# A change to a kernel

A Trainium2 kernel in raw Bass. Each change is traced through the code before it is run; then its result is given, and at the end why.

## The inputs

The reference program's inputs, by name, type and shape:

~~~text
L0_attn_hidden_states: float32 [4, 256, 512]
L0_attn_Wq: float32 [512, 4096]
L0_attn_bq: float32 [4096]
L0_attn_Wk: float32 [512, 4096]
L0_attn_bk: float32 [4096]
L0_attn_Wv: float32 [512, 4096]
L0_attn_bv: float32 [4096]
L0_attn_Wo: float32 [4096, 512]
L0_attn_bo: float32 [512]
L0_attn_gq: float32 [4096]
L0_attn_gk: float32 [4096]
L0_ffn_lora_A: float32 [8, 16, 512]
L0_ffn_lora_B: float32 [8, 512, 16]
L0_ffn_W: float32 [512, 512]
L0_ffn_bias: float32 [512]
L0_ffn_lora_weights: float32 [8]
L0_c: float32 [4, 512]
L0_wmod: float32 [512, 3072]
~~~

## The kernel

This version passes the check below. Parts that the changes do not touch are left out, as marked.

~~~python
import concourse.bass as bass
from concourse import mybir
from concourse.alu_op_type import AluOpType as ALU
from contextlib import ExitStack
F32 = mybir.dt.float32
F32R = mybir.dt.float32r
ACT = mybir.ActivationFunctionType
AX = mybir.AxisListType
B, S, D = 4, 256, 512
H, HD = 32, 128
INNER = H * HD
T = B * S
P = 128
KT = D // P
NT = T // P
QT = S // P
HALF = T // 2
NG = H // 2
UNITS = 2 * B
NU = NG * UNITS
LN_EPS, RMS_EPS = 1e-5, 1e-6
SOFTMAX_SCALE = HD ** -0.5
NR, RANK = 8, 16
LORA_SCALE = 2.0
PARTS = ((0, 0), (0, 1), (1, 0))
SA, CA, GA, SB, CB, GB = range(6)
LAST_PAIR = {0: (0, 1), 1: (2, 3), 2: (4, 5)}
def after(eng, sem, n):
    if isinstance(n, int) and n <= 0:
        return
    eng.wait_ge(sem, n)
# ... lines 32 to 36 left out
def adaln_block(nc, x, wq, bq, wk, bk, wv, bv, wo, bo, gq, gk, lora_a, lora_b, w_ffn, b_ffn,
                lora_w, c, wmod, out):
    ctx = ExitStack()
    with ctx:
        def sb(name, shape, dt=F32):
            return ctx.enter_context(nc.sbuf_tensor(name, shape, dt))
        def sem(name):
            return ctx.enter_context(nc.semaphore(name))
        qk_dram = nc.dram_tensor("qk_spill", [H, 2, P, T], F32, kind="Internal").ap()
        gate_dram = nc.dram_tensor("gate_rows", [2, B, D], F32, kind="Internal").ap()
        hT = [sb("hT_hi", [P, KT, T], F32R), sb("hT_lo", [P, KT, T], F32R)]
        attn = sb("attn", [P, NT, D])
        v = [sb("v_hi", [P, NT, 2 * HD], F32R), sb("v_lo", [P, NT, 2 * HD], F32R)]
        wv_raw = sb("wv_raw", [P, KT, 2 * HD])
        wvs = [sb("wv_hi", [P, KT, 2 * HD], F32R), sb("wv_lo", [P, KT, 2 * HD], F32R)]
        wo_raw = sb("wo_raw", [P, 2, D])
        wos = [sb("wo_hi", [P, 2, D], F32R), sb("wo_lo", [P, 2, D], F32R)]
        qk_raw = sb("qk_raw", [P, 2, 2, T])
        qks = [sb("qk_hi", [P, 2, 2, T], F32R), sb("qk_lo", [P, 2, 2, T], F32R)]
        prob = sb("prob", [P, 2, QT, S])
        pT = [sb("pT_hi", [P, 2, QT, S], F32R), sb("pT_lo", [P, 2, QT, S], F32R)]
        oT = [sb("oT_hi", [P, 2, T], F32R), sb("oT_lo", [P, 2, T], F32R)]
        rk = sb("rk", [P, T])
        wstage = sb("wstage", [P, 4096])
        ident = sb("ident", [P, P])
        ones = sb("ones", [P, P])
# ... lines 63 to 69 stand in the diff
        stats = sb("stats", [P, NT, 6])
        mv = sb("mv", [P, NT, 2])
        norm = sb("norm", [P, 4, NT])
        rms = sb("rms", [P, 4, 2 * NT])
        qscale = sb("qscale", [P, 2, NT])
        rowmax = sb("rowmax", [P, 2, QT])
        negmax = sb("negmax", [P, 2, QT])
        rowsum = sb("rowsum", [P, 2, QT])
        rowinv = sb("rowinv", [P, 2, QT])
        lora_coef = sb("lora_coef", [P, 2])
        gate_row = sb("gate_row", [B, 2, D])
        gate_sign = sb("gate_sign", [B, 2, D])
        w_raw = wstage[:, 0:2048].rearrange("p (j w k n) -> p j w k n", j=2, w=2, k=KT)
        ws = [t[:, :, :, 0:D].rearrange("p j w (k n) -> p j w k n", k=KT) for t in qks]
        square = attn[:, 0:4, :]
        sumsq = attn[:, 4:8, :]
        x_sb = qk_raw[:, :, :, :].rearrange("p j w t -> p (j w t)").rearrange("p (n d) -> p n d", n=NT)
        wmod_a = attn[:, :, :].rearrange("p n d -> p (n d)").rearrange("p (k m) -> p k m", k=KT)
        wmod_b = wstage[:, :].rearrange("p (k m) -> p k m", k=KT)
        h_tmp = [prob[:, n, :, :].rearrange("p q s -> p (q s)") for n in range(2)] + [
            rk[:, n * HALF:(n + 1) * HALF] for n in range(2)]
        ffn_raw = qk_raw[:, 0, :, :].rearrange("p w t -> p (w t)").rearrange("p (o d) -> p o d", o=KT)
        lora_a_raw = qk_raw[:, 1, 0, 0:D]
        lora_b_raw = qk_raw[:, 1, 0, D:2 * D]
        ffnT = [t[:, 0, :, :].rearrange("p w t -> p (w t)").rearrange("p (k o) -> p k o", k=KT) for t in qks]
        aT = [t[:, :, :].rearrange("p k n -> p (k n)")[:, 0:D] for t in wvs]
        bT = [t[:, :, :].rearrange("p k n -> p (k n)")[:, D:2 * D] for t in wvs]
# ... lines 97 to 101 left out
        bank = [ctx.enter_context(nc.psum_tensor(f"bank{i}", [P, 512], F32)) for i in range(8)]
        s_bank = [bank[0], bank[1]]
        pT_bank = [bank[2], bank[3]]
        o_bank = [bank[4], bank[5]]
        aux_bank = [bank[6], bank[7]]
        x_in = [sem(f"x_in{i}") for i in range(NT // 2)]
        small_in, mod_in = sem("small_in"), sem("mod_in")
# ... lines 109 to 116 stand in the diff
            sem("xn_ready"), sem("hT_mm"), sem("h_affine"), sem("hT_hi_ready"), sem("hT_lo_ready"))
        w_in = [sem("w_in0"), sem("w_in1")]
        w_hi, w_lo = sem("w_hi"), sem("w_lo")
        proj_mm, squared, summed, scaled = sem("proj_mm"), sem("squared"), sem("summed"), sem("scaled")
        spilled = [sem("spilled0"), sem("spilled1")]
        rms_mm, rms_var, rms_root, rms_cols = sem("rms_mm"), sem("rms_var"), sem("rms_root"), sem("rms_cols")
        rk_mm, rk_ready = sem("rk_mm"), sem("rk_ready")
        wv_in, wo_in, bo_in = sem("wv_in"), sem("wo_in"), sem("bo_in")
        wv_hi, wv_lo, wo_hi, wo_lo = sem("wv_hi_done"), sem("wv_lo_done"), sem("wo_hi_done"), sem("wo_lo_done")
        qk_in = [sem("qk_in0"), sem("qk_in1")]
        k_normed, qk_hi, qk_lo = sem("k_normed"), sem("qk_hi_done"), sem("qk_lo_done")
        score_mm, max_done, negmax_done, exp_done, inv_done, prob_ready = (
            sem("score_mm"), sem("max_done"), sem("negmax_done"), sem("exp_done"), sem("inv_done"), sem("prob_ready"))
        pT_mm, pT_hi, pT_lo = sem("pT_mm"), sem("pT_hi_done"), sem("pT_lo_done")
        o_mm, o_hi, o_lo = sem("o_mm"), sem("o_hi_done"), sem("o_lo_done")
        v_mm, v_hi, v_lo = sem("v_mm"), sem("v_hi_done"), sem("v_lo_done")
        wo_mm, attn_added = sem("wo_mm"), sem("attn_added")
        ffn_in, ffn_mm, ffn_hi, ffn_lo = sem("ffn_in"), sem("ffn_mm"), sem("ffn_hi"), sem("ffn_lo")
        gate_stored, gate_in, bias_in, x_again = (
            sem("gate_stored"), sem("gate_in"), sem("bias_in"), [sem(f"x_again{i}") for i in range(B)])
        gate_mm, lora_in = sem("gate_mm"), sem("lora_in")
        gate_ready, gate_w_in = sem("gate_ready"), sem("gate_w_in")
        attn_gated, x_under, last_gated, x_done = sem("attn_gated"), sem("x_under"), sem("last_gated"), sem("x_done")
        var2, root2, xn2, h2_mm, h2_affine, h2_hi, h2_lo = (
            sem("var2"), sem("root2"), sem("xn2"), sem("h2_mm"), sem("h2_affine"), sem("h2_hi"), sem("h2_lo"))
        hl_mm, hl_hi, hl_lo = sem("hl_mm"), sem("hl_hi"), sem("hl_lo")
        bias_gated, x_biased, out_mm, out_gated, out_ready, stored = (
            sem("bias_gated"), sem("x_biased"), sem("out_mm"), sem("out_gated"), sem("out_ready"), sem("stored"))
        x_tiles = x.rearrange("b (q p) d -> p (b q) d", p=P)
        out_tiles = out.rearrange("b (q p) d -> p (b q) d", p=P)
        wmod_t = wmod.rearrange("(k p) m -> p k m", p=P)
# ... lines 148 to 150 left out
        def at(ap, i):
            if isinstance(i, int):
                return ap[i]
            return ap[bass.ds(i, 1)].rearrange("o ... -> (o ...)") if len(ap.shape) == 1 else drop(ap[bass.ds(i, 1)])
        def drop(ap):
            names = "abcdefg"[:len(ap.shape) - 1]
            return ap.rearrange(f"o {' '.join(names)} -> (o {names[0]}) {' '.join(names[1:])}")
# ... lines 158 to 163 stand in the diff
                for w in range(2):
# ... lines 165 to 189 stand in the diff
                last = isinstance(g, int) and g == NG - 1
                if not last:
                    for j in range(2):
                        after(sp, qk_lo, 2 * (2 * g + j) + 2)
                        load_qk(g + 1, j)
                if isinstance(g, int) and g == 0:
                    after(sp, mod_ready, 4)
                    for i, m in enumerate((GA, GB)):
                        sp.dma_start(wmod_b[:, :, i * D:(i + 1) * D], wmod_t[:, :, m * D:(m + 1) * D]).then_inc(gate_w_in, 16)
                if last:
                    after(sp, gate_ready, 2)
                    sp.dma_start(gate_dram.rearrange("g b d -> b g d"), gate_row[:, :, :]).then_inc(gate_stored, 16)
                    sp.wait_ge(gate_stored, 16)
                    for g in range(2):
                        sp.dma_start(gates[:, g], gate_dram[g].rearrange("(a b) d -> a b d", a=1).to_broadcast([P, B, D])).then_inc(gate_in, 16)
            loop_peeled(sp, NG, pair_b)
            after(sp, qk_lo, 2 * (H - 1))
            sp.dma_start(ffn_raw, w_ffn.rearrange("(o p) d -> p o d", p=P)).then_inc(ffn_in, 16)
            after(sp, qk_lo, 2 * H)
            sp.dma_start(lora_a_raw, lora_a.rearrange("n r d -> (n r) d")).then_inc(lora_in, 16)
            for n in range(NR):
                sp.dma_start(lora_b_raw.rearrange("p (o n r) -> p o n r", n=NR, r=RANK)[:, :, n, :],
                             lora_b[n].rearrange("(o p) r -> p o r", p=P)).then_inc(lora_in, 16)
            after(sp, ffn_mm, 6)
            for t in range(0, NT, 2):
                sp.dma_start(x_sb[:, t:t + 2, :], x_tiles[:, t:t + 2, :]).then_inc(x_again[t // 2], 16)
            after(sp, wo_lo, NG)
            sp.dma_start(bias_bc, b_ffn.rearrange("(a d) -> a d", a=1).to_broadcast([P, D])).then_inc(bias_in, 16)
            for t in range(NT):
                after(sp, out_ready, t + 1)
                sp.dma_start(out_tiles[:, t, :], attn[:, t, :]).then_inc(stored, 16)
            sp.wait_ge(stored, 16 * NT)
        @block.gpsimd
        def _(pool):
            nc.gpsimd.memset(ones[:], 1.0).then_inc(ones_ready, 1)
            nc.gpsimd.memset(ident[:], 0.0).then_inc(ident_ready, 1)
            pool.wait_ge(ident_ready, 1)
            nc.gpsimd.affine_select(out=ident[:], in_=ident[:], compare_op=ALU.not_equal, fill=1.0, base=0,
# ... lines 228 to 230 left out
            def pair_a(g):
                for j in range(2):
                    h = 2 * g + j
                    for s in range(4):
                        after(pool, squared, 4 * h + s + 1)
                        after(pool, summed, 4 * h - 4 + s + 1)
                        if isinstance(g, int) and h == 0:
                            nc.gpsimd.tensor_copy(sumsq[:, s], square[:, s]).then_inc(summed, 1)
                        else:
                            nc.gpsimd.tensor_tensor(sumsq[:, s], sumsq[:, s], square[:, s], ALU.add).then_inc(summed, 1)
            def split_lo(dst, raw, hi, done):
                nc.gpsimd.tensor_tensor(dst, raw, hi.bitcast(F32), ALU.subtract).then_inc(done, 1)
# ... lines 243 to 250 stand in the diff
                after(pool, wv_hi, g + 1)
                split_lo(wvs[1][:, :, :], wv_raw[:, :, :], wvs[0][:, :, :], wv_lo)
            def lo_wo(g):
                after(pool, wo_hi, g + 1)
# ... lines 255 to 261 stand in the diff
            def pair_b(g):
                last = isinstance(g, int) and g == NG - 1
                if not last:
                    after(pool, wv_lo, g + 1)
                    pool.dma_start(wv_raw[:, :, :], at(wv_t, g + 1)).then_inc(wv_in, 16)
                    norm_k(g + 1, 0)
                    lo_wv(g + 1)
                    lo_qk(g + 1, 0)
                lo_wo(g)
                if not last:
                    after(pool, wo_lo, g + 1)
                    pool.dma_start(wo_raw[:, :, :], at(wo_t, g + 1)).then_inc(wo_in, 16)
                    norm_k(g + 1, 1)
                    lo_qk(g + 1, 1)
            loop_peeled(pool, NG, pair_b)
            pool.wait_ge(gate_in, 32)
            for t in range(NT):
                pool.wait_ge(attn_added, 8 * (NG - 2) + t + 1)
                nc.gpsimd.tensor_tensor(attn[:, t], attn[:, t], gates[:, 0, t // QT], ALU.mult).then_inc(attn_gated, 1)
            for t in range(NT):
                pool.wait_ge(attn_gated, t + 1)
                pool.wait_ge(x_again[t // 2], 16)
                nc.gpsimd.tensor_tensor(attn[:, t], attn[:, t], x_sb[:, t], ALU.add).then_inc(x_under, 1)
            pool.wait_ge(bias_in, 16)
            for b in range(B):
                after(pool, x_biased, 2 * b - 2)
                nc.gpsimd.tensor_tensor(gb_bias[:, b % 2], gates[:, 1, b], bias_bc, ALU.mult).then_inc(bias_gated, 1)
                pool.wait_ge(bias_gated, b + 1)
                for t in (2 * b, 2 * b + 1):
                    pool.wait_ge(xn2, t + 1)
# ... lines 292 to 307 stand in the diff
                if n == 0:
                    act.wait_ge(mod_ready, 2)
                if n >= 4:
                    act.wait_ge(hT_lo_ready, n - 3)
                for i in range(2):
                    b = 2 * half + i
                    nc.scalar.activation(h_tmp[n % 4][:, i * S:(i + 1) * S], bank[n][:, i * S:(i + 1) * S], ACT.Identity,
                                         scale=mod1[:, 1, k, b:b + 1], bias=mod1[:, 0, k, b:b + 1]).then_inc(h_affine, 1)
            def pair_a(g):
                for j in range(2):
                    h = 2 * g + j
                    for s in range(4):
                        w = s // 2
                        after(act, proj_mm, 4 * h + s + 1)
                        after(act, summed, 4 * h - 4 + s + 1)
                        if s == 0:
                            after(act, vec_now_a, h + 1)
                        nc.scalar.activation(square[:, s], bank[4 * j + s][:, :], ACT.Square,
                                             bias=vec_now[:, j, w:w + 1]).then_inc(squared, 1)
            def hi_copy(dst, src, done):
                nc.scalar.activation(dst, src, ACT.Copy).then_inc(done, 1)
# ... lines 329 to 335 left out
                hi_copy(wos[0][:, :, :], wo_raw[:, :, :], wo_hi)
            def hi_qk(g, j, w):
                h = 2 * g + j
                if w:
                    after(act, k_normed, h + 1)
                else:
# ... lines 342 to 348 stand in the diff
                hi_copy(v[0][:, s, :], aux_bank[s % 2][:, 0:2 * HD], v_hi)
            def exp(g, u, i):
                b = i % B
                after(act, negmax_done, u + 1)
                after(act, pT_mm, u - 1)
                for q in range(QT):
                    t = QT * b + q
                    nc.scalar.activation(prob[:, i % 2, q, :], s_bank[i % 2][:, q * S:(q + 1) * S], ACT.Exp,
                                         scale=qscale[:, 0, t:t + 1], bias=negmax[:, i % 2, q:q + 1],
# ... lines 358 to 365 left out
                if b == 0:
                    after(act, vec_now_b, h + 1)
                nc.scalar.activation(oT[0][:, j, b * S:(b + 1) * S], o_bank[i % 2][:, 0:S], ACT.Identity,
                                     bias=vec_now[:, j, 4:5]).then_inc(o_hi, 1)
            def root(b):
                act.wait_ge(var2, b + 1)
# ... lines 372 to 382 stand in the diff
            for s in range(4, NT):
                hi_v(s, s)
            hi_qk(0, 1, 0)
            hi_qk(0, 1, 1)
            exp(0, 0, 0)
            exp(0, 1, 1)
            hi_pT(0, 0)
            exp(0, 2, 2)
            def pair_b(g):
                first, last = isinstance(g, int) and g == 0, isinstance(g, int) and g == NG - 1
                for i in range(UNITS):
# ... lines 394 to 398 left out
                    if i in (1, 2) and not last:
                        hi_qk(g + 1, 0, i - 1)
                    if i == 4:
                        hi_wo(g)
                    if i in (5, 6) and not last:
                        hi_qk(g + 1, 1, i - 5)
# ... lines 405 to 415 left out
                            root(i - B - 2)
            def hi_ffn(n):
                act.wait_ge(ffn_mm, n + 1)
                ps = aux_bank[n % 2]
                if n < 4:
                    hi_copy(ffnT[0][:, n, :], ps[:, :], ffn_hi)
# ... lines 422 to 428 stand in the diff
                for half in range(2):
                    n = 2 * b + half
                    act.wait_ge(h2_mm, n + 1)
                    after(act, h2_lo, n - 1)
                    for i in range(2):
                        k = 2 * half + i
                        nc.scalar.activation(h2_tmp[:, n % 2, i * S:(i + 1) * S], bank[half][:, i * S:(i + 1) * S],
                                             ACT.Identity, scale=mod2[:, 1, k, b:b + 1],
                                             bias=mod2[:, 0, k, b:b + 1]).then_inc(h2_affine, 1)
                    act.wait_ge(h2_affine, 2 * n + 2)
                    nc.scalar.activation(hT[0][:, 2 * half:2 * half + 2, b * S:(b + 1) * S],
                                         h2_tmp[:, n % 2, :].rearrange("p (k t) -> p k t", k=2), ACT.Copy).then_inc(h2_hi, 1)
            def hi_hl(b):
                act.wait_ge(hl_mm, b + 1)
                hi_copy(hlT[0][:, b * S:(b + 1) * S], bank[2 + b % 2][:, 0:S], hl_hi)
# ... lines 444 to 451 left out
        def _(dve):
            steps = [0]
            def link(ins):
                steps[0] += 1
                ins.then_inc(dve_step, 1)
                dve.wait_ge(dve_step, steps[0])
            def newton(y, var, tmp):
                link(nc.vector.tensor_tensor(tmp, y, y, ALU.mult))
# ... lines 460 to 494 stand in the diff
                after(dve, proj_mm, 4 * (h - 1))
                for w in range(2):
                    nc.vector.tensor_copy(ws[0][:, j, w], w_raw[:, j, w]).then_inc(w_hi, 1)
                for w in range(2):
                    after(dve, w_hi, 2 * h + w + 1)
                    nc.vector.tensor_tensor(ws[1][:, j, w], w_raw[:, j, w], ws[0][:, j, w].bitcast(F32),
                                            ALU.subtract).then_inc(w_lo, 1)
            def take_vectors(h, j, done):
                src = vec[:, :, h:h + 1] if isinstance(h, int) else vec[:, :, bass.ds(h, 1)]
                nc.vector.tensor_scalar(vec_now[:, j, :], src.rearrange("p a o -> p (a o)"), 1.0, None, ALU.mult).then_inc(done, 1)
            split_w(0, 0)
            modulation(mod1, bank[1], 0)
            dve.wait_ge(vec_mm, 1)
            nc.vector.tensor_copy(vec[:, :, :], bank[2][:, 0:5 * H].rearrange("p (a h) -> p a h", a=5)).then_inc(vec_ready, 1)
            dve.wait_ge(vec_ready, 1)
            for n in range(2 * KT):
                half, k = divmod(n, KT)
                dve.wait_ge(h_affine, 2 * n + 2)
                hi = hT[0][:, k, half * HALF:(half + 1) * HALF]
                nc.vector.tensor_copy(hi, h_tmp[n % 4]).then_inc(hT_hi_ready, 1)
                dve.wait_ge(hT_hi_ready, n + 1)
                nc.vector.tensor_tensor(hT[1][:, k, half * HALF:(half + 1) * HALF], h_tmp[n % 4], hi.bitcast(F32),
                                        ALU.subtract).then_inc(hT_lo_ready, 1)
            def pair_a(g):
                for j in range(2):
# ... lines 520 to 522 left out
                    elif not (isinstance(g, int) and g == NG - 1):
# ... lines 524 to 526 left out
                    after(dve, spilled[j], 32 * g)
                    after(dve, vec_now_a, h + 1)
                    for s in range(4):
                        w, half = divmod(s, 2)
                        after(dve, squared, 4 * h + s + 1)
                        nc.vector.tensor_scalar(qk_raw[:, j, w, half * HALF:(half + 1) * HALF], bank[4 * j + s][:, :],
                                                vec_now[:, j, w:w + 1], vec_now[:, j, 2 + w:3 + w],
                                                ALU.add, ALU.mult).then_inc(scaled, 1)
            loop_peeled(dve, NG, pair_a)
            def lo_v(n, s):
                after(dve, v_hi, n + 1)
                nc.vector.tensor_tensor(v[1][:, s, :], aux_bank[s % 2][:, 0:2 * HD], v[0][:, s, :].bitcast(F32),
                                        ALU.subtract).then_inc(v_lo, 1)
            for s in range(2):
                lo_v(s, s)
            dve.wait_ge(rms_mm, 1)
            nc.vector.tensor_scalar(rms[:, 0, :], bank[2][:, 0:2 * NT], 1.0 / INNER, RMS_EPS, ALU.mult, ALU.add).then_inc(rms_var, 1)
            dve.wait_ge(rms_root, 1)
            link(nc.vector.reciprocal(rms[:, 2, :], rms[:, 1, :]))
            newton(rms[:, 2, :], rms[:, 0, :], rms[:, 3, :]).then_inc(rms_cols, 1)
            dve.wait_ge(rms_cols, 1)
            nc.vector.tensor_scalar(qscale[:, 0, :], rms[:, 2, 0:NT], SOFTMAX_SCALE, None, ALU.mult)
            nc.vector.tensor_scalar(qscale[:, 1, :], rms[:, 2, 0:NT], -SOFTMAX_SCALE, None, ALU.mult)
            for s in range(2, 4):
                lo_v(s, s)
            dve.wait_ge(rk_mm, 1)
            for i in range(2):
                nc.vector.tensor_copy(rk[:, i * HALF:(i + 1) * HALF], bank[i][:, :]).then_inc(rk_ready, 1)
# ... lines 555 to 561 stand in the diff
                after(dve, score_mm, u + 1)
                nc.vector.tensor_reduce(rowmax[:, i % 2, :], s_bank[i % 2][:, :].rearrange("p (q s) -> p q s", q=QT),
                                        AX.X, ALU.max).then_inc(max_done, 1)
                after(dve, max_done, u + 1)
                nc.vector.tensor_tensor(negmax[:, i % 2, :], rowmax[:, i % 2, :], qscale[:, 1, QT * b:QT * (b + 1)],
                                        ALU.mult).then_inc(negmax_done, 1)
            def normalise(u, i):
                after(dve, exp_done, QT * (u + 1))
                nc.vector.reciprocal(rowinv[:, i % 2, :], rowsum[:, i % 2, :]).then_inc(inv_done, 1)
                after(dve, inv_done, u + 1)
                for q in range(QT):
                    last = nc.vector.tensor_scalar(prob[:, i % 2, q, :], prob[:, i % 2, q, :], rowinv[:, i % 2, q:q + 1],
                                                   None, ALU.mult)
                last.then_inc(prob_ready, 1)
            def lo_pT(u, i):
                after(dve, pT_hi, u + 1)
                nc.vector.tensor_tensor(pT[1][:, i % 2, :, :], pT_bank[i % 2][:, :].rearrange("p (k q) -> p k q", k=QT),
                                        pT[0][:, i % 2, :, :].bitcast(F32), ALU.subtract).then_inc(pT_lo, 1)
            def lo_o(u, i, h):
# ... lines 581 to 583 left out
                nc.vector.scalar_tensor_tensor(out=oT[1][:, j, b * S:(b + 1) * S], in0=o_bank[i % 2][:, 0:S],
                                               scalar=vec_now[:, j, 4:5], in1=oT[0][:, j, b * S:(b + 1) * S].bitcast(F32),
                                               op0=ALU.add, op1=ALU.subtract).then_inc(o_lo, 1)
            def add_attn(g, t):
                after(dve, wo_mm, 8 * g + t + 1)
                nc.vector.tensor_tensor(attn[:, t, :], aux_bank[t % 2][:, :], attn[:, t, :], ALU.add).then_inc(attn_added, 1)
            def residual(b):
                two = (2 * b, 2 * b + 1)
                for t in two:
                    dve.wait_ge(wo_mm, 8 * (NG - 1) + t + 1)
                    dve.wait_ge(x_under, t + 1)
                    nc.vector.tensor_tensor(x_sb[:, t, :], aux_bank[t % 2][:, :], gates[:, 0, b, :], ALU.mult).then_inc(last_gated, 1)
                for t in two:
                    dve.wait_ge(last_gated, t + 1)
                    nc.vector.tensor_tensor(x_sb[:, t, :], x_sb[:, t, :], attn[:, t, :], ALU.add).then_inc(x_done, 1)
                for t in two:
                    dve.wait_ge(x_done, t + 1)
                    last = nc.vector.bn_stats(stats[:, t, :], x_sb[:, t, :])
                link(last)
                for t in two:
                    last = nc.vector.bn_aggr(mv[:, t, :], stats[:, t, :])
                link(last)
                nc.vector.tensor_scalar(norm[:, 0, 2 * b:2 * b + 2], mv[:, 2 * b:2 * b + 2, 1], LN_EPS, None, ALU.add).then_inc(var2, 1)
            def normed(b):
                two = slice(2 * b, 2 * b + 2)
                dve.wait_ge(root2, b + 1)
                link(nc.vector.reciprocal(norm[:, 2, two], norm[:, 1, two]))
                link(newton(norm[:, 2, two], norm[:, 0, two], norm[:, 3, two]))
                for t in (2 * b, 2 * b + 1):
                    nc.vector.tensor_scalar(attn[:, t, :], x_sb[:, t, :], mv[:, t, 0:1], norm[:, 2, t:t + 1],
                                            ALU.subtract, ALU.mult).then_inc(xn2, 1)
            maxima(0, 0)
            maxima(1, 1)
            normalise(0, 0)
            normalise(1, 1)
# ... lines 619 to 625 stand in the diff
                    u = UNITS * g + i
                    if not (last and i + 1 >= UNITS):
                        lo_pT(u + 1, (i + 1) % UNITS)
                    if not (last and i + 3 >= UNITS):
                        maxima(u + 3, (i + 3) % UNITS)
                    if i < B and not first:
                        for t in (2 * i, 2 * i + 1):
# ... lines 633 to 639 left out
                    if i >= B and not last:
                        for s in (2 * (i - B), 2 * (i - B) + 1):
                            lo_v(8 * (g + 1) + s, s)
                    if first and i == B - 1:
                        modulation(mod2, aux_bank[0], 1)
                        dve.wait_ge(bo_in, 16)
# ... lines 646 to 654 left out
            def lo_ffn(n):
                ps = aux_bank[n % 2]
                dve.wait_ge(ffn_hi, n + 1)
                if n < 4:
                    nc.vector.tensor_tensor(ffnT[1][:, n, :], ps[:, :], ffnT[0][:, n, :].bitcast(F32), ALU.subtract).then_inc(ffn_lo, 1)
                elif n == 4:
                    nc.vector.tensor_tensor(aT[1], ps[:, :], aT[0].bitcast(F32), ALU.subtract).then_inc(ffn_lo, 1)
                else:
                    nc.vector.scalar_tensor_tensor(out=bT[1], in0=ps[:, :], scalar=lora_coef[:, 1:2], in1=bT[0].bitcast(F32),
                                                   op0=ALU.mult, op1=ALU.subtract).then_inc(ffn_lo, 1)
            def clamp_gates():
                for m in range(2):
                    ps = aux_bank[m][0:B, :]
                    dve.wait_ge(gate_mm, m + 1)
                    link(nc.vector.tensor_scalar(gate_sign[:, m, :], ps, 0.0, 2.0, ALU.is_ge, ALU.mult))
                    link(nc.vector.tensor_scalar(gate_sign[:, m, :], gate_sign[:, m, :], 1.0, None, ALU.subtract))
                    link(nc.vector.tensor_tensor(gate_row[:, m, :], ps, gate_sign[:, m, :], ALU.mult))
                    nc.vector.scalar_tensor_tensor(out=gate_row[:, m, :], in0=gate_row[:, m, :], scalar=0.25,
                                                   in1=gate_sign[:, m, :], op0=ALU.max, op1=ALU.mult).then_inc(gate_ready, 1)
            loop_peeled(dve, NG, pair_b)
            def lo_h2(b):
                for half in range(2):
                    n = 2 * b + half
                    dve.wait_ge(h2_hi, n + 1)
                    part = (slice(None), slice(2 * half, 2 * half + 2), slice(b * S, (b + 1) * S))
                    nc.vector.tensor_tensor(hT[1][part], h2_tmp[:, n % 2, :].rearrange("p (k t) -> p k t", k=2),
                                            hT[0][part].bitcast(F32), ALU.subtract).then_inc(h2_lo, 1)
            def lo_hl(b):
                dve.wait_ge(hl_hi, b + 1)
                nc.vector.tensor_tensor(hlT[1][:, b * S:(b + 1) * S], bank[2 + b % 2][:, 0:S],
                                        hlT[0][:, b * S:(b + 1) * S].bitcast(F32), ALU.subtract).then_inc(hl_lo, 1)
            def finish(b):
                for t in (2 * b, 2 * b + 1):
                    dve.wait_ge(out_mm, t + 1)
                    nc.vector.tensor_tensor(attn[:, t, :], bank[4 + t % 2][:, :], gates[:, 1, b, :], ALU.mult).then_inc(out_gated, 1)
                    dve.wait_ge(out_gated, t + 1)
                    dve.wait_ge(x_biased, t + 1)
                    nc.vector.tensor_tensor(attn[:, t, :], attn[:, t, :], x_sb[:, t, :], ALU.add).then_inc(out_ready, 1)
# ... lines 693 to 701 left out
                    finish(b - 1)
        @block.tensor
        def _(pe):
            mm = nc.tensor.matmul
            def product(out_, lhs, rhs, steps):
                n = len(steps) * len(PARTS)
                for i, (k, (a, b)) in enumerate([(k, p) for k in steps for p in PARTS]):
# ... lines 709 to 718 stand in the diff
            def mod_columns(ps, w, tiles=range(2 * KT)):
                for m in tiles:
                    for k in range(KT):
                        last = mm(ps[:, m * B:(m + 1) * B], w[:, k, m * P:(m + 1) * P], cT[:, k, :],
                                  start=k == 0, stop=k == KT - 1)
                return last
            def x_transposes(n):
                half, k = divmod(n, KT)
                pe.wait_ge(xn_ready, 4 * half + 4)
                for t in range(4):
                    last = nc.tensor.transpose(bank[n][:, t * P:(t + 1) * P], x_sb[:, 4 * half + t, k * P:(k + 1) * P], ident[:])
                last.then_inc(hT_mm, 1)
            pe.wait_ge(cT_ready, 1)
            pe.wait_ge(mod_in, 16)
            mod_columns(bank[1], wmod_a).then_inc(mod_mm, 1)
            x_transposes(0)
            pe.wait_ge(mod_ready, 2)
            x_transposes(1)
# ... lines 737 to 758 stand in the diff
                after(pe, wv_lo, g + 1)
                if s == 0 and isinstance(g, int) and g == 1:
                    pe.wait_ge(mod_ready, 4)
                if s < 2 and isinstance(g, int) and g == 0:
                    pe.wait_ge(scaled, 4 * H)
                elif s >= 2 or (isinstance(g, int) and g == 1):
                    after(pe, v_lo, n - 1)
                else:
                    after(pe, attn_added, 8 * (g - 2) + 6 + s + 1)
                product(aux_bank[s % 2][:, 0:2 * HD], lambda a, k: hT[a][:, k, s * P:(s + 1) * P],
# ... lines 769 to 776 stand in the diff
                values(0, s)
            pe.wait_ge(rms_cols, 1)
            for t in range(NT):
                last = mm(bank[t // 4][:, (t % 4) * P:(t % 4 + 1) * P], rms[:, 2, NT + t:NT + t + 1].to_broadcast([P, P]),
                          ident[:], start=True, stop=True)
            last.then_inc(rk_mm, 1)
            for s in range(4, NT):
                values(0, s)
            def scores(g, u, i):
                j, b = divmod(i, B)
                if b == 0:
                    after(pe, qk_lo, 2 * (2 * g + j) + 2)
                for q in range(QT):
                    rows = slice(b * S + q * P, b * S + (q + 1) * P)
                    last = product(s_bank[i % 2][:, q * S:(q + 1) * S], lambda a, _: qks[a][:, j, 0, rows],
                                   lambda a, _: qks[a][:, j, 1, b * S:(b + 1) * S], [0])
                last.then_inc(score_mm, 1)
            def transposes(u, i):
                after(pe, prob_ready, u + 1)
                after(pe, pT_lo, u - 1)
                for k in range(QT):
                    for q in range(QT):
                        last = nc.tensor.transpose(pT_bank[i % 2][:, k * S + q * P:k * S + (q + 1) * P],
                                                   prob[:, i % 2, q, k * P:(k + 1) * P], ident[:])
# ... lines 801 to 808 left out
            def project(g, t):
                after(pe, wo_lo, g + 1)
                after(pe, o_lo, 8 * g + B + t // 2 + 1)
                if isinstance(g, int) and g == NG - 1:
                    if t < 2:
                        pe.wait_ge(attn_added, 8 * (NG - 2) + 6 + t + 1)
                    else:
                        pe.wait_ge(last_gated, t - 1)
                elif isinstance(g, int) and g == NG - 2 and t >= 2:
# ... lines 818 to 825 left out
            def ffn_weights(n):
# ... lines 827 to 830 left out
                pe.wait_ge(attn_added, 8 * (NG - 2) + n + 1)
                for i in range(KT):
# ... lines 833 to 844 left out
            pe.wait_ge(rk_ready, 2)
# ... lines 846 to 849 left out
            def pair_b(g):
                first, last = isinstance(g, int) and g == 0, isinstance(g, int) and g == NG - 1
                for i in range(UNITS):
# ... lines 853 to 863 left out
                    if i < B and first:
                        if i == 0:
                            pe.wait_ge(mod_in, 32)
# ... lines 867 to 893 left out
            def lora_down(b):
                pe.wait_ge(h2_lo, 2 * b + 2)
                after(pe, hl_lo, b - 1)
                product(bank[2 + b % 2][:, 0:S], lambda a, k: aT[a][:, k * P:(k + 1) * P],
                        lambda a, k: hT[a][:, k, b * S:(b + 1) * S], range(KT)).then_inc(hl_mm, 1)
# ... lines 899 to 935 left out
~~~

## The check

Each version is built for the chip and then run in the instruction-level simulator with its race detector on. The run must end, and the outputs must be finite and agree with the reference within bounds. A version can fail by a data race, a semaphore race, a deadlock, NaN or inf, wrong values, a read of memory that it has not written, or a refusal by the build. The simulator fills memory that was never written with NaN and refuses most reads of bytes that still belong to an earlier tile.

## Change 1, to the kernel above

~~~diff
--- before.py
+++ after.py
@@ -63,7 +63,8 @@
         vec_rows = sb("vec_rows", [H, 5, HD])
         vec = sb("vec", [P, 5, H])
         vec_now = sb("vec_now", [P, 2, 5])
-        c_row = sb("c_row", [B, 3, D])
+        c_row = sb("c_row", [B, D])
+        silu = sb("silu", [P, 4, KT * B])
         cT = sb("cT", [P, KT, B])
         mod1 = sb("mod1", [P, 2, KT, B])
         mod2 = sb("mod2", [P, 2, KT, B])
@@ -109,8 +110,9 @@
         ident_ready, ones_ready = sem("ident_ready"), sem("ones_ready")
         dve_step = sem("dve_step")
         stat_ready, root_ready = sem("stat_ready"), sem("root_ready")
-        c_exp, c_ready, cT_mm, cT_ready = sem("c_exp"), sem("c_ready"), sem("cT_mm"), sem("cT_ready")
+        c_in, c_exp, cT_mm, cT_ready = sem("c_in"), sem("c_exp"), sem("cT_mm"), sem("cT_ready")
         vec_mm, vec_ready = sem("vec_mm"), sem("vec_ready")
+        coef_ready = sem("coef_ready")
         vec_now_a, vec_now_b = sem("vec_now_a"), sem("vec_now_b")
         mod_mm, mod_ready = sem("mod_mm"), sem("mod_ready")
         xn_ready, hT_mm, h_affine, hT_hi_ready, hT_lo_ready = (
@@ -158,6 +160,7 @@
         block = ctx.enter_context(nc.Block())
         @block.sync
         def _(sp):
+            sp.dma_start(wmod_a[:, :, :], wmod_t[:, :, 0:2 * D]).then_inc(mod_in, 16)
             for t in range(0, NT, 2):
                 sp.dma_start(x_sb[:, t:t + 2, :], x_tiles[:, t:t + 2, :]).then_inc(x_in[t // 2], 16)
             def load_w(h, j):
@@ -165,25 +168,26 @@
                     sp.dma_start(w_raw[:, j, w], at(w_t[w], h)).then_inc(w_in[j], 16)
             for j in range(2):
                 load_w(j, j)
+            def load_qk(g, j):
+                for w in (1, 0):
+                    sp.dma_start(qk_raw[:, j, w, :], at(qk_dram, 2 * g + j)[w]).then_inc(qk_in[j], 16)
             def pair_a(g):
                 for j in range(2):
                     h = 2 * g + j
                     if not (isinstance(g, int) and g == NG - 1):
                         after(sp, w_lo, 2 * h + 2)
                         load_w(h + 2, j)
+                    if isinstance(g, int) and h == H - 1:
+                        after(sp, spilled[0], 32 * NG)
+                        load_qk(0, 0)
                     for w in range(2):
                         after(sp, scaled, 4 * h + 2 * w + 2)
                         sp.dma_start(at(qk_dram, h)[w], qk_raw[:, j, w, :]).then_inc(spilled[j], 16)
             loop_peeled(sp, NG, pair_a)
+            after(sp, spilled[1], 32 * NG)
+            load_qk(0, 1)
             after(sp, w_lo, 2 * H)
             sp.dma_start(wmod_b[:, :, :], wmod_t[:, :, SB * D:(CB + 1) * D]).then_inc(mod_in, 16)
-            def load_qk(g, j):
-                for w in range(2):
-                    sp.dma_start(qk_raw[:, j, w, :], at(qk_dram, 2 * g + j)[w]).then_inc(qk_in[j], 16)
-            for j in range(2):
-                after(sp, spilled[j], 32 * NG)
-            for j in range(2):
-                load_qk(0, j)
             after(sp, rms_mm, 1)
             sp.dma_start(attn[:, :, :], bo.rearrange("(a b d) -> a b d", a=1, b=1).to_broadcast([P, NT, D])).then_inc(bo_in, 16)
             def pair_b(g):
@@ -243,8 +247,8 @@
             def norm_k(g, j):
                 after(pool, qk_in[j], 32 * (g + 1))
                 nc.gpsimd.tensor_tensor(qk_raw[:, j, 1, :], qk_raw[:, j, 1, :], rk[:, :], ALU.mult).then_inc(k_normed, 1)
-            def lo_qk(g, j):
-                for w in range(2):
+            def lo_qk(g, j, parts=(0, 1)):
+                for w in parts:
                     after(pool, qk_hi, 2 * (2 * g + j) + w + 1)
                     split_lo(qks[1][:, j, w, :], qk_raw[:, j, w, :], qks[0][:, j, w, :], qk_lo)
             def lo_wv(g):
@@ -255,7 +259,7 @@
                 split_lo(wos[1][:, :, :], wo_raw[:, :, :], wos[0][:, :, :], wo_lo)
             lo_wv(0)
             loop_peeled(pool, NG, pair_a)
-            lo_qk(0, 0)
+            lo_qk(0, 0, (0,))
             pool.wait_ge(rk_ready, 2)
             norm_k(0, 1)
             lo_qk(0, 1)
@@ -292,16 +296,16 @@
                     nc.gpsimd.tensor_tensor(x_sb[:, t], x_sb[:, t], gb_bias[:, b % 2], ALU.add).then_inc(x_biased, 1)
         @block.scalar
         def _(act):
-            act.dma_start(c_row[:, 0, :], c).then_inc(small_in, 16)
+            act.dma_start(c_row[:, :], c).then_inc(c_in, 16)
             for i, a in enumerate((bq, bk, gq, gk, bv)):
                 act.dma_start(vec_rows[:, i, :], a.rearrange("(h n) -> h n", n=HD)).then_inc(small_in, 16)
             lw = lora_w.rearrange("(n a b) -> n a b", a=1, b=1)
             act.dma_start(lora_coef[:, 0:1], lw.to_broadcast([NR, RANK, 1])).then_inc(small_in, 16)
-            act.dma_start(wmod_a[:, :, :], wmod_t[:, :, 0:2 * D]).then_inc(mod_in, 16)
-            act.wait_ge(small_in, 112)
-            nc.scalar.activation(c_row[:, 1, :], c_row[:, 0, :], ACT.Exp, scale=-1.0).then_inc(c_exp, 1)
-            act.wait_ge(stat_ready, 1)
-            nc.scalar.activation(norm[:, 1, :], norm[:, 0, :], ACT.Sqrt).then_inc(root_ready, 1)
+            act.wait_ge(cT_mm, 1)
+            nc.scalar.activation(silu[:, 1, :], bank[0][:, 0:KT * B], ACT.Exp, scale=-1.0).then_inc(c_exp, 1)
+            for half in range(2):
+                act.wait_ge(stat_ready, half + 1)
+                nc.scalar.activation(norm[:, 1, 4 * half:4 * half + 4], norm[:, 0, 4 * half:4 * half + 4], ACT.Sqrt).then_inc(root_ready, 1)
             for n in range(2 * KT):
                 half, k = divmod(n, KT)
                 act.wait_ge(hT_mm, n + 1)
@@ -342,7 +346,7 @@
                     after(act, qk_in[j], 32 * (g + 1))
                 after(act, score_mm, 4 * (h - 1))
                 if isinstance(g, int) and g == 0:
-                    act.wait_ge(proj_mm, 4 * H)
+                    act.wait_ge(proj_mm, 4 * (H - 1 + j))
                 hi_copy(qks[0][:, j, w, :], qk_raw[:, j, w, :], qk_hi)
             def hi_v(n, s):
                 after(act, v_mm, n + 1)
@@ -372,11 +376,11 @@
                 nc.scalar.activation(norm[:, 1, 2 * b:2 * b + 2], norm[:, 0, 2 * b:2 * b + 2], ACT.Sqrt).then_inc(root2, 1)
             hi_wv(0)
             loop_peeled(act, NG, pair_a)
+            hi_qk(0, 0, 0)
             for s in range(2):
                 hi_v(s, s)
             act.wait_ge(rms_var, 1)
             nc.scalar.activation(rms[:, 1, :], rms[:, 0, :], ACT.Sqrt).then_inc(rms_root, 1)
-            hi_qk(0, 0, 0)
             for s in range(2, 4):
                 hi_v(s, s)
             hi_qk(0, 0, 1)
@@ -422,7 +426,7 @@
                 elif n == 4:
                     hi_copy(aT[0], ps[:, :], ffn_hi)
                 else:
-                    act.wait_ge(dve_step, 1)
+                    act.wait_ge(coef_ready, 1)
                     nc.scalar.activation(bT[0], ps[:, :], ACT.Copy, scale=lora_coef[:, 1:2]).then_inc(ffn_hi, 1)
             loop_peeled(act, NG, pair_b)
             def affine(b):
@@ -460,35 +464,38 @@
                 link(nc.vector.tensor_tensor(tmp, tmp, var, ALU.mult))
                 link(nc.vector.tensor_scalar(tmp, tmp, -0.5, 1.5, ALU.mult, ALU.add))
                 return nc.vector.tensor_tensor(y, y, tmp, ALU.mult)
-            dve.wait_ge(small_in, 112)
-            link(nc.vector.tensor_scalar(lora_coef[:, 1:2], lora_coef[:, 0:1], LORA_SCALE, None, ALU.mult))
             dve.wait_ge(c_exp, 1)
-            link(nc.vector.tensor_scalar(c_row[:, 1, :], c_row[:, 1, :], 1.0, None, ALU.add))
-            link(nc.vector.reciprocal(c_row[:, 2, :], c_row[:, 1, :]))
-            nc.vector.tensor_tensor(c_row[:, 1, :], c_row[:, 0, :], c_row[:, 2, :], ALU.mult).then_inc(c_ready, 1)
-            for t in range(NT):
-                if t % 2 == 0:
-                    dve.wait_ge(x_in[t // 2], 16)
-                last = nc.vector.bn_stats(stats[:, t, :], x_sb[:, t, :])
-            link(last)
-            for t in range(NT):
-                last = nc.vector.bn_aggr(mv[:, t, :], stats[:, t, :])
-            link(last)
-            link(nc.vector.tensor_scalar(norm[:, 0, :], mv[:, :, 1], LN_EPS, None, ALU.add))
-            nc.vector.tensor_copy(norm[:, 3, :], mv[:, :, 0]).then_inc(stat_ready, 1)
-            dve.wait_ge(cT_mm, 1)
-            nc.vector.tensor_copy(cT[:, :, :], bank[0][:, 0:KT * B].rearrange("p (k b) -> p k b", k=KT)).then_inc(cT_ready, 1)
-            dve.wait_ge(root_ready, 1)
-            link(nc.vector.reciprocal(norm[:, 2, :], norm[:, 1, :]))
-            link(newton(norm[:, 2, :], norm[:, 0, :], norm[:, 3, :]))
-            for t in range(NT):
-                nc.vector.tensor_scalar(x_sb[:, t, :], x_sb[:, t, :], mv[:, t, 0:1], norm[:, 2, t:t + 1],
-                                        ALU.subtract, ALU.mult).then_inc(xn_ready, 1)
+            link(nc.vector.tensor_copy(silu[:, 0, :], bank[0][:, 0:KT * B]))
+            link(nc.vector.tensor_scalar(silu[:, 2, :], silu[:, 1, :], 1.0, None, ALU.add))
+            link(nc.vector.reciprocal(silu[:, 3, :], silu[:, 2, :]))
+            nc.vector.tensor_tensor(cT[:, :, :].rearrange("p k b -> p (k b)"), silu[:, 0, :], silu[:, 3, :],
+                                    ALU.mult).then_inc(cT_ready, 1)
+            dve.wait_ge(small_in, 96)
+            nc.vector.tensor_scalar(lora_coef[:, 1:2], lora_coef[:, 0:1], LORA_SCALE, None, ALU.mult).then_inc(coef_ready, 1)
             def modulation(dst, ps, n):
                 cols = ps[:, 0:2 * KT * B].rearrange("p (m k b) -> p m k b", m=2, k=KT)
                 dve.wait_ge(mod_mm, n + 1)
                 nc.vector.tensor_copy(dst[:, 0], cols[:, 0]).then_inc(mod_ready, 1)
                 nc.vector.tensor_scalar(dst[:, 1], cols[:, 1], 1.0, None, ALU.add).then_inc(mod_ready, 1)
+            def start_norm(half):
+                four = slice(4 * half, 4 * half + 4)
+                for t in range(4 * half, 4 * half + 4):
+                    if t % 2 == 0:
+                        dve.wait_ge(x_in[t // 2], 16)
+                    last = nc.vector.bn_stats(stats[:, t, :], x_sb[:, t, :])
+                link(last)
+                for t in range(4 * half, 4 * half + 4):
+                    last = nc.vector.bn_aggr(mv[:, t, :], stats[:, t, :])
+                link(last)
+                nc.vector.tensor_scalar(norm[:, 0, four], mv[:, four, 1], LN_EPS, None, ALU.add).then_inc(stat_ready, 1)
+                dve.wait_ge(root_ready, half + 1)
+                link(nc.vector.reciprocal(norm[:, 2, four], norm[:, 1, four]))
+                link(newton(norm[:, 2, four], norm[:, 0, four], norm[:, 3, four]))
+                for t in range(4 * half, 4 * half + 4):
+                    nc.vector.tensor_scalar(x_sb[:, t, :], x_sb[:, t, :], mv[:, t, 0:1], norm[:, 2, t:t + 1],
+                                            ALU.subtract, ALU.mult).then_inc(xn_ready, 1)
+            for half in range(2):
+                start_norm(half)
             def split_w(g, j):
                 h = 2 * g + j
                 after(dve, w_in[j], 32 * (g + 1))
@@ -555,7 +562,12 @@
             dve.wait_ge(qk_in[0], 32)
             dve.wait_ge(rk_ready, 2)
             nc.vector.tensor_tensor(qk_raw[:, 0, 1, :], qk_raw[:, 0, 1, :], rk[:, :], ALU.mult).then_inc(k_normed, 1)
-            for s in range(4, NT):
+            for s in range(4, 6):
+                lo_v(s, s)
+            dve.wait_ge(qk_hi, 2)
+            nc.vector.tensor_tensor(qks[1][:, 0, 1, :], qk_raw[:, 0, 1, :], qks[0][:, 0, 1, :].bitcast(F32),
+                                    ALU.subtract).then_inc(qk_lo, 1)
+            for s in range(6, NT):
                 lo_v(s, s)
             def maxima(u, i):
                 b = i % B
@@ -619,7 +631,6 @@
             lo_pT(0, 0)
             maxima(2, 2)
             normalise(2, 2)
-            dve.wait_ge(bo_in, 16)
             def pair_b(g):
                 first, last = isinstance(g, int) and g == 0, isinstance(g, int) and g == NG - 1
                 for i in range(UNITS):
@@ -709,10 +720,11 @@
                     last = mm(out_, lhs(a, k), rhs(b, k), start=i == 0, stop=i == n - 1)
                 return last
             pe.wait_ge(ident_ready, 2)
-            pe.wait_ge(c_ready, 1)
+            pe.wait_ge(c_in, 16)
             for k in range(KT):
-                last = nc.tensor.transpose(bank[0][:, k * B:(k + 1) * B], c_row[:, 1, k * P:(k + 1) * P], ident[0:B, 0:B])
+                last = nc.tensor.transpose(bank[0][:, k * B:(k + 1) * B], c_row[:, k * P:(k + 1) * P], ident[0:B, 0:B])
             last.then_inc(cT_mm, 1)
+            pe.wait_ge(small_in, 96)
             for i in range(5):
                 last = nc.tensor.transpose(bank[2][:, i * H:(i + 1) * H], vec_rows[:, i, :], ident[0:H, 0:H])
             last.then_inc(vec_mm, 1)
@@ -737,22 +749,25 @@
             pe.wait_ge(vec_ready, 1)
             for n in range(2, 2 * KT):
                 x_transposes(n)
-            pe.wait_ge(hT_lo_ready, 2 * KT)
             def pair_a(g):
                 for j in range(2):
                     h = 2 * g + j
                     for w in range(2):
                         after(pe, w_lo, 2 * h + w + 1)
                         after(pe, scaled, 4 * (h - 2) + 2 * w + 2)
-                        for k in range(KT):
-                            for i, (a, b) in enumerate(PARTS):
-                                for half in range(2):
-                                    done = k == KT - 1 and i == len(PARTS) - 1
-                                    last = mm(bank[4 * j + 2 * w + half][:, :], ws[a][:, j, w, k, :],
-                                              hT[b][:, k, half * HALF:(half + 1) * HALF],
-                                              start=k == 0 and i == 0, stop=done)
-                                    if done:
-                                        last.then_inc(proj_mm, 1)
+                        steps = [(k, i, half) for k in range(KT) for i in range(len(PARTS)) for half in range(2)]
+                        if isinstance(g, int) and h == 0:
+                            steps.sort(key=lambda step: step[2])
+                        for k, i, half in steps:
+                            a, b = PARTS[i]
+                            if isinstance(g, int) and h == 0 and w == 0:
+                                pe.wait_ge(hT_lo_ready, KT * half + k + 1)
+                            done = k == KT - 1 and i == len(PARTS) - 1
+                            last = mm(bank[4 * j + 2 * w + half][:, :], ws[a][:, j, w, k, :],
+                                      hT[b][:, k, half * HALF:(half + 1) * HALF],
+                                      start=k == 0 and i == 0, stop=done)
+                            if done:
+                                last.then_inc(proj_mm, 1)
             loop_peeled(pe, NG, pair_a)
             def values(g, s):
                 n = 8 * g + s
@@ -769,8 +784,9 @@
                         lambda b, k: wvs[b][:, k, :], range(KT)).then_inc(v_mm, 1)
             for s in range(2):
                 values(0, s)
-            pe.wait_ge(summed, 4 * H)
             for t in range(2 * NT):
+                if t % 4 == 0:
+                    pe.wait_ge(summed, 4 * (H - 1) + t // 4 + 1)
                 last = mm(bank[2][:, t:t + 1], sumsq[:, t // 4, (t % 4) * P:(t % 4 + 1) * P], ones[:, 0:1], start=True, stop=True)
             last.then_inc(rms_mm, 1)
             for s in range(2, 4):
~~~

### Trace

1. Hunks in order.
- Buffers: `c_row` shrinks to `[B, D]`; `silu` `[P, 4, 16]` is new.
- Semaphores: `c_in`, `coef_ready` added; `c_ready` dropped.
- sync: `wmod_a` load moves here; `load_qk` loads w in order (1, 0), and the first loads move into and just after `pair_a`.
- gpsimd: `lo_qk` gains `parts`; the first call does only w=0.
- scalar: `c` DMA on `c_in`; Exp reads `bank[0]`; Sqrt is per half; `hi_qk` waits on `proj_mm` 4*(H-1+j); `hi_qk(0,0,0)` moves up; `coef_ready` replaces a `dve_step` wait.
- vector: silu on the transposed columns; `start_norm(half)`; the low part of (0,0,1) is done here with `.then_inc(qk_lo, 1)` between `lo_v(5)` and `lo_v(6)`; one early `bo_in` wait goes.
- tensor: raw `c_row` is transposed after `c_in`; `small_in` 96; head 0 is half-major with `hT_lo_ready` waits; `summed` waits are per group.

2. Space: `c_row` falls from 6 KiB to 2 KiB per partition and `silu` adds 256 bytes. Use shrinks.

3. `small_in`: five vector DMAs plus `lora_coef` give 6*16 = 96, and both waits are for 96. `c` has its own semaphore, waited for in full at 16.

4. Is the silu chain ordered? PE writes `bank[0][:, 0:16]` and increments `cT_mm`; scalar reads after `cT_mm` 1 and writes `silu[:,1]`, then `c_exp`. Vector waits on `c_exp` before touching `bank[0]`, so the two engines do not collide. `silu` rows 0, 2, 3 are each linked before use. `x_transposes(0)` overwrites `bank[0]` only after PE's `cT_ready`, which follows both reads. Each row of `silu` is written before it is read, and PSUM is a legal source for both engines.

5. `coef_ready`: scalar waits for it before `bT[0]`. Vector's later read in `lo_ffn(n)` follows `ffn_hi` n+1 from that scalar instruction, so the chain covers it.

6. `start_norm`: half 0 writes `norm[:,0,0:4]` and makes `stat_ready` 1; scalar writes `norm[:,1,0:4]` and makes `root_ready` 1; vector continues. Half 1 uses 4:8 and counts of 2. Scalar needs nothing from `hT_mm` before its second Sqrt, so there is no cycle. `xn_ready` reaches 4 then 8, matching `4 * half + 4`. The old copy into `norm[:,3]` only fed scratch space.

7. Does `mod_in` mix two loads? `wmod_a` gives 16; `wmod_b` is issued after `w_lo` 64, which lies behind `proj_mm`, and so behind PE's wait for `mod_in` 16. The counts are separated.

8. Head 0: after sorting, half 0 with k=0..3 waits for `hT_lo_ready` 1..4, and half 1 waits for 5..8. The vector loop counts n+1 with n = 4*half+k, the same number. Half 0 writes `bank[0]`, whose affine reads ended before `hT_lo_ready` 1; half 1 writes `bank[1]`, read before count 2. For w=1, banks 2 and 3 follow count 8. Each bank has one accumulation group with `start` at its first matmul. `proj_mm` still counts half 0, then half 1.

9. First `load_qk`: at h=31 `spilled[0]` must reach 512 = 16 pairs of 32, and all j=0 spills have already been issued. `qk_raw[:,0]` is then free and `qk_dram[0]` is complete. j=1 waits for `spilled[1]` 512 after its own last spill. No cycle appears. Both w loads make 32 and every consumer waits for 32, so the reversed order is harmless.

10. `hi_qk(0,0,0)` writes over `ws[0][:,0]`, last used by h=30. It waits for `proj_mm` 4*31 = 124, which is exactly h=0..30. For j=1 the wait is 128. This is sufficient.

11. `summed`: t=0,4,8,12 wait for 125..128; gpsimd increments in s order. The remaining `bo_in` wait stands in `pair_b` at i == B-1 of the first trip; `add_attn` under `i < B and not first` lies after it. Lines 646 to 654 are left out and cannot be judged.

12. `lo_qk(0, 0, (0,))` drops a wait. The former call also waited for `qk_hi` 2 for w=1, and `qk_hi` 2 comes from `hi_qk(0,0,1)`, which waits `after(act, k_normed, h + 1)` = 1. So formerly gpsimd reached `norm_k(0,1)` only after scalar had passed its wait on `k_normed` 1. Now gpsimd waits for `qk_hi` 1, then `rk_ready` 2, then `qk_in[1]` 32, and runs `norm_k(0,1)` with `.then_inc(k_normed, 1)`.

13. Who else increments `k_normed`? Vector's multiply of `qk_raw[:, 0, 1, :]` by `rk` does, after `qk_in[0]` 32 and `rk_ready` 2. Is it ordered against gpsimd's? Both can start once `rk_ready` reaches 2; `qk_hi` 1 needs only `hi_qk(0,0,0)`, which precedes `rms_root`. Neither waits on the other. The architecture page of the Trainium skill states that engines run in parallel and synchronise only through semaphores. So `k_normed` 0 to 1 can be vector's k for head 0 or gpsimd's k for head 1.

14. What does the wait guard? `hi_qk(0,0,1)` waits for `k_normed` 1 and copies `qk_raw[:, 0, 1, :]`. Other waits in front of it: `qk_in[0]` at most (for w=0), `proj_mm` 124, `rms_var` 1, which vector gives before its multiply, and `hi_v(0)` to `hi_v(3)` through `v_mm`. `values(0,3)` needs `v_lo` 2, which lies before the vector multiply. Nothing printed makes scalar wait for vector's multiply itself. If gpsimd's increment lands first, scalar reads head 0's k while vector still writes it.

15. `qk_lo` shows the same pattern. gpsimd gives (0,0,0), vector gives (0,0,1), then gpsimd gives (0,1,0) after `qk_hi` 3. PE's `scores(0,...)` waits for `qk_lo` 2. Is vector's increment before gpsimd's second? `qk_hi` 3 follows `hi_v(7)`, which needs `v_mm` 8; `values(0,7)` needs `v_lo` 6, that is `lo_v(5)`, which sits just before vector's low split. `lo_v(6)`, which would have covered it, is not needed. So 2 can be met by gpsimd's two increments, without the low part of k for head 0. The sync wait `after(sp, qk_lo, 2)` before `load_qk(1,0)` is exposed too.

16. Is timing a rescue? Vector's fp32 two-input op runs at about twice gpsimd's speed, by the GPSIMD page of the Trainium skill, and both begin at about the same moment. Vector's increment therefore probably comes first and the values may be right. That is no ordering edge, and the check runs with its race detector on.

17. Weighing: start-up, the `hT` overlap and the early loads hold. The first fault is `k_normed` 1, met by either of two unordered increments; `qk_lo` 2 follows with the same defect. The underlying overlap is also a data race, but the wait with ambiguous increments is likely met first, since vector's increment probably comes first; the missing order between the two increments stands on every schedule. Forecast: the run should be refused as a semaphore race.

Verdict before the run: it fails with a semaphore race (chance of passing: 7 in 100).

### Result

The version failed with a semaphore race.

~~~text
SemaphoreRace: Activation (I-721) waits for semaphore $152 k_normed >= 1, which can be met by DVE (I-1494) (incremented it to 1) and also by Pool (I-390) (incremented it to 2): on hardware the wait may pass after either.
~~~

## Trying a fix

Steps 12 to 14 found it: Activation waits for `k_normed` >= 1, which DVE's head 0 multiply or Pool's `norm_k(0, 1)` can meet. Pool must first wait for DVE's count. Step 15's twin on `qk_lo` needs a wait for 2 before `lo_qk(0, 1)`.

~~~diff
--- before.py
+++ after.py
@@ -262,5 +262,7 @@
             lo_qk(0, 0, (0,))
             pool.wait_ge(rk_ready, 2)
+            pool.wait_ge(k_normed, 1)
             norm_k(0, 1)
+            pool.wait_ge(qk_lo, 2)
             lo_qk(0, 1)
             def pair_b(g):
~~~

Pool's `k_normed` 2 now follows DVE's 1, and Pool's `qk_lo` 3 follows both increments behind 2, so each reader's count has one meaning. The new risk is a cycle, but DVE's multiply and low split need only `lo_v(5)`, `qk_in[0]`, `rk_ready` and `qk_hi` 2, none of which needs `norm_k(0, 1)`. A second fault in the reordered start-up or a left-out line remains possible, though the printed waits hold. Chance of passing: 86 in 100.

The patched version passed the check.

The run confirms that both orders suffice for the check; the patched version was not run on a chip. The patch cures both faults: each Pool increment now follows the DVE increment it could stand in for. It gives up the overlap of `norm_k(0, 1)` with DVE's multiply, and of `lo_qk(0, 1)` with DVE's low split. "Pool must first wait" is too strict: a separate semaphore for DVE would also do. The two waits were not tested apart.

## Why change 1 failed

The rule that decides the case: for a wait for at least a count, an increment that the wait does not count but that could stand in for one it counts must be ordered after that wait or after the increments it counted. The message names a wait whose count either of two unordered increments can meet.

In the passing kernel `lo_qk(0, 0)` supplied the order: its w=1 part waited for `qk_hi` 2, which scalar gives only after its wait for `k_normed` 1.

A chip could be harmed (not run): with Pool first, scalar may copy head 0's k before or while vector scales it. The SBUF page's exclusive port lock lets a Pool op that starts first block vector's two-input op.

The trace in hindsight. The cause was reached correctly. Steps 12 to 14 decided it. Recounted: 6*16 = 96, 32*16 = 512, 4*31 = 124, `summed` 125 to 128, `v_lo` 2 and 6, `qk_hi` 3; all agree. Step 11 left lines 646 to 654 unjudged. Step 16's "probably comes first" was a guess; the failing run shows vector first, in the simulator only. The second fault, in step 15, is not named by the message; the patched version does not have it, since Pool now waits for `qk_lo` 2 before `lo_qk(0, 1)`.

To carry over. When part of one engine's work moves to another engine, check whether the removed part carried a wait that ordered increments of a shared semaphore, and whether each count that is waited for can still be met by only one set of increments.
